# Expert-pass row ring moved into the attention row buffer with twenty slots, and scatter signalling merged into one DMA semaphore

A Trainium2 kernel in raw Bass, reviewed for correctness before it was run.

## The reference

~~~python
import numpy as np
import jax
import jax.numpy as jnp
def _softmax(x, axis=-1):
    return jax.nn.softmax(x, axis=axis)
def _gelu(x):
    return jax.nn.gelu(x, approximate=True)
def _silu(x):
    return jax.nn.silu(x)
def _sigmoid(x):
    return jax.nn.sigmoid(x)
def _layernorm(x, axis=-1, eps=1e-05):
    m = jnp.mean(x, axis=axis, keepdims=True)
    v = jnp.var(x, axis=axis, keepdims=True)
    return (x - m) / jnp.sqrt(v + eps)
def _scatter_add(tgt, idx, src, axis=0):
    return tgt.at[idx].add(src)
def _segment_sum(src, seg, n):
    return jax.ops.segment_sum(src, seg, n)
kernel_name = 'mk_prb_d1_jaxref_r8_142960'
def setup_inputs(seed: int=0):
    np.random.seed(seed)
    _w = jnp.asarray
    def _L0_attn_setup():
        import jax, jax.numpy as jnp
        import numpy as np
        D_MODEL = 128
        LN_EPS = 1e-05
        DEN_EPS = 1e-06
        def _layer_norm(x, g, b):
            mu = jnp.mean(x, axis=-1, keepdims=True)
            var = jnp.mean(jnp.square(x - mu), axis=-1, keepdims=True)
            return (x - mu) * jax.lax.rsqrt(var + LN_EPS) * g + b
        key = jax.random.key(seed)
        ks = jax.random.split(key, 7)
        s = 1.0 / np.sqrt(D_MODEL)
        x = jax.random.normal(ks[0], (4, 256, D_MODEL), dtype=jnp.float32)
        qkv_w = jax.random.uniform(ks[1], (D_MODEL, 3 * D_MODEL), jnp.float32, -s, s)
        qkv_b = jax.random.uniform(ks[2], (3 * D_MODEL,), jnp.float32, -s, s)
        gate_w = jax.random.uniform(ks[3], (D_MODEL, D_MODEL), jnp.float32, -s, s)
        gate_b = jax.random.uniform(ks[4], (D_MODEL,), jnp.float32, -s, s)
        ln_g = jnp.ones((D_MODEL,), jnp.float32)
        ln_b = jnp.zeros((D_MODEL,), jnp.float32)
        return {'x': x, 'qkv_w': qkv_w, 'qkv_b': qkv_b, 'gate_w': gate_w, 'gate_b': gate_b, 'ln_g': ln_g, 'ln_b': ln_b}
    _L0_attn_in = _L0_attn_setup()
    def _L0_ffn_setup():
        import jax, jax.numpy as jnp
        import numpy as np
        B, T, D, E, FF, K = (4, 128, 128, 8, 256, 2)
        SINKHORN_ITERS = 3
        def _sinkhorn(log_alpha, iters=SINKHORN_ITERS):
            for _ in range(iters):
                log_alpha = log_alpha - jax.nn.logsumexp(log_alpha, axis=-1, keepdims=True)
                log_alpha = log_alpha - jax.nn.logsumexp(log_alpha, axis=-2, keepdims=True)
            gates = jnp.exp(log_alpha)
            return gates / (jnp.sum(gates, axis=-1, keepdims=True) + 1e-08)
        key = jax.random.key(seed)
        ks = jax.random.split(key, 7)
        scale = 0.02
        return {'x': jax.random.normal(ks[0], (B, T, D), dtype=jnp.float32), 'router_w': jax.random.normal(ks[1], (E, D), dtype=jnp.float32) * scale, 'router_b': jnp.zeros((E,), dtype=jnp.float32), 'temperature': jnp.ones((1,), dtype=jnp.float32) * 0.5, 'wg': jax.random.normal(ks[2], (E, D, FF), dtype=jnp.float32) * scale, 'wp': jax.random.normal(ks[3], (E, D, FF), dtype=jnp.float32) * scale, 'wo': jax.random.normal(ks[4], (E, FF, D), dtype=jnp.float32) * scale}
    _L0_ffn_in = _L0_ffn_setup()
    _d = {'L0_attn_x': _L0_attn_in['x'], 'L0_attn_qkv_w': _L0_attn_in['qkv_w'], 'L0_attn_qkv_b': _L0_attn_in['qkv_b'], 'L0_attn_gate_w': _L0_attn_in['gate_w'], 'L0_attn_gate_b': _L0_attn_in['gate_b'], 'L0_attn_ln_g': _L0_attn_in['ln_g'], 'L0_attn_ln_b': _L0_attn_in['ln_b'], 'L0_ffn_router_w': _L0_ffn_in['router_w'], 'L0_ffn_router_b': _L0_ffn_in['router_b'], 'L0_ffn_temperature': _L0_ffn_in['temperature'], 'L0_ffn_wg': _L0_ffn_in['wg'], 'L0_ffn_wp': _L0_ffn_in['wp'], 'L0_ffn_wo': _L0_ffn_in['wo']}
    _x0 = _d['L0_attn_x']
    _d['L0_attn_x'] = jax.random.normal(jax.random.fold_in(jax.random.key(seed), 1), (8, 1024, 128), dtype=_x0.dtype)
    del _x0
    return _d
def reference(L0_attn_x, L0_attn_qkv_w, L0_attn_qkv_b, L0_attn_gate_w, L0_attn_gate_b, L0_attn_ln_g, L0_attn_ln_b, L0_ffn_router_w, L0_ffn_router_b, L0_ffn_temperature, L0_ffn_wg, L0_ffn_wp, L0_ffn_wo):
    def _L0_attn_ref(x, qkv_w, qkv_b, gate_w, gate_b, ln_g, ln_b):
        import jax, jax.numpy as jnp
        import numpy as np
        D_MODEL = 128
        LN_EPS = 1e-05
        DEN_EPS = 1e-06
        def _layer_norm(x, g, b):
            mu = jnp.mean(x, axis=-1, keepdims=True)
            var = jnp.mean(jnp.square(x - mu), axis=-1, keepdims=True)
            return (x - mu) * jax.lax.rsqrt(var + LN_EPS) * g + b
        B, T, D = x.shape
        xn = _layer_norm(x, ln_g, ln_b)
        qkv = xn @ qkv_w + qkv_b
        q, k, v = jnp.split(qkv, 3, axis=-1)
        gate = jax.nn.sigmoid(xn @ gate_w + gate_b)
        k = k * gate
        q = jax.nn.elu(q) + 1.0
        k = jax.nn.elu(k) + 1.0
        attn = jnp.einsum('btd,bsd->bts', q, k)
        mask = jnp.tril(jnp.ones((T, T), dtype=attn.dtype))
        attn = attn * mask
        out_num = jnp.einsum('bts,bsd->btd', attn, v)
        k_cumsum = jnp.cumsum(k, axis=1)
        out_den = jnp.sum(q * k_cumsum, axis=-1, keepdims=True) + DEN_EPS
        return out_num / out_den
    def _L0_ffn_ref(x, router_w, router_b, temperature, wg, wp, wo):
        import jax, jax.numpy as jnp
        import numpy as np
        B, T, D, E, FF, K = (4, 128, 128, 8, 256, 2)
        SINKHORN_ITERS = 3
        def _sinkhorn(log_alpha, iters=SINKHORN_ITERS):
            for _ in range(iters):
                log_alpha = log_alpha - jax.nn.logsumexp(log_alpha, axis=-1, keepdims=True)
                log_alpha = log_alpha - jax.nn.logsumexp(log_alpha, axis=-2, keepdims=True)
            gates = jnp.exp(log_alpha)
            return gates / (jnp.sum(gates, axis=-1, keepdims=True) + 1e-08)
        temp = jnp.maximum(temperature, 0.1)
        scores = (jnp.einsum('btd,ed->bte', x, router_w) + router_b) / temp
        gates = _sinkhorn(scores)
        topk_vals, topk_idx = jax.lax.top_k(gates, K)
        topk_gates = topk_vals / (jnp.sum(topk_vals, axis=-1, keepdims=True) + 1e-08)
        g = jax.nn.relu(jnp.einsum('btd,edf->btef', x, wg))
        p = jnp.einsum('btd,edf->btef', x, wp)
        all_out = jnp.einsum('btef,efd->bted', g * p, wo)
        gathered = jnp.take_along_axis(all_out, topk_idx[..., None], axis=2)
        expert_out = jnp.sum(gathered * topk_gates[..., None], axis=2)
        return x + expert_out
    x = L0_attn_x
    xn = _layernorm(x, axis=-1)
    x = x + _L0_attn_ref(xn, L0_attn_qkv_w, L0_attn_qkv_b, L0_attn_gate_w, L0_attn_gate_b, L0_attn_ln_g, L0_attn_ln_b) + _L0_ffn_ref(xn, L0_ffn_router_w, L0_ffn_router_b, L0_ffn_temperature, L0_ffn_wg, L0_ffn_wp, L0_ffn_wo)
    return x
_drawn_inputs = setup_inputs
def setup_inputs(seed=0):
    import zlib
    import numpy as np
    out = dict(_drawn_inputs(seed))
    spreads = {'L0_attn_ln_g': (1.0, 0.6), 'L0_attn_ln_b': (0.0, 0.691), 'L0_ffn_router_b': (0.0, 0.8)}
    factors = {'L0_attn_gate_w': 64.0,
     'L0_attn_gate_b': 64.0,
     'L0_ffn_router_w': 8.0,
     'L0_ffn_wg': 8.0,
     'L0_ffn_wp': 8.0,
     'L0_ffn_wo': 8.0,
     'L0_attn_qkv_w': 3.398,
     'L0_attn_qkv_b': 5.718}
    for name, (base, spread) in spreads.items():
        noise = np.random.default_rng([zlib.crc32(name.encode()), seed]).standard_normal(out[name].shape)
        drawn = base * np.exp(spread * noise) if base else spread * noise
        out[name] = jnp.asarray(drawn.astype(out[name].dtype))
    for name, factor in factors.items():
        out[name] = (out[name] * factor).astype(out[name].dtype)
    return out
~~~

## The kernel before

This version passed the check below.

Parts that the change does not touch are left out, as marked.

~~~python
from contextlib import ExitStack
import concourse.bass as bass
from concourse import mybir
F32 = mybir.dt.float32
F32R = mybir.dt.float32r
BF16 = mybir.dt.bfloat16
I32 = mybir.dt.int32
U32 = mybir.dt.uint32
ALU = mybir.AluOpType
ACT = mybir.ActivationFunctionType
AX_X = mybir.AxisListType.X
LN_EPS = 1e-5
DEN_EPS = 1e-6
GATE_EPS = 1e-8
SINKHORN_ITERS = 3
TEMP_MIN = 0.1
BIG = 4.0
def sparse_block_kernel(nc, x, qkv_w, qkv_b, gate_w, gate_b, ln_g, ln_b,
                        router_w, router_b, temperature, wg, wp, wo, out):
    P = nc.NUM_PARTITIONS
    B, T, D = x.shape
    E, _, FF = wg.shape
    C = T // P
    NT = B * C
    G = 4
    GW = G * P
    NG = NT // G
    GB = C // G
    D1 = D + 1
    FB = FF // P
    NTOK = NT * P
    K = E - 1
    K2 = 2 * K
    W = 2 * P
    NBLOCK = NT // 2 + K - 1
    PAIRS = (NT - K + 1) // 2
    SINGLES = NT + K - 1 - 2 * PAIRS
    NE = PAIRS + SINGLES
    NB = 10
    AHEAD = 2
    LEAD = 6
    SOON = 52
    PACK = 8
    NPACK = -(-NE // PACK)
    BASE, Z = slice(0, D), slice(D, 2 * D)
    GATE_UP, TOKEN, GATE_LOW, SLOT_UP = range(2 * D, 2 * D + 4)
    ROW_UP, ROW = 2 * D + 2, 2 * D + 4
    NOWHERE = 2 * NBLOCK * W
    LV, V1 = E + D1, slice(E, E + D1)
    HIGH, LOW, DOWN = slice(0, 2 * FF), slice(2 * FF, 4 * FF), slice(4 * FF, 4 * FF + FB * D)
    W_EXPERT = DOWN.stop
    assert D == P and C == 8 and GB == 2 and FB == 2 and K * NT <= 512
    x_view = x.rearrange("b (c p) d -> b p c d", p=P)
    out_rows = out.rearrange("b t d -> (b t) d")
    by_lower = nc.dram_tensor("by_lower", ((NBLOCK + 1) * W, ROW), F32).ap()
    by_upper = nc.dram_tensor("by_upper", ((NBLOCK + 1) * W, ROW_UP), F32).ap()
    FIRST_PASS = [*range(LEAD), *range(PAIRS, NE), *range(LEAD, PAIRS)]
    def listed(n):
        return FIRST_PASS[n] if n < NE else n - NE
    def width(n):
        return 1 + (listed(n) < PAIRS)
# ... lines 62 to 65 left out
    def gone_after(n):
        return 16 * sum(width(m) for m in range(n % NB, n + 1, NB))
    with ExitStack() as ctx:
        def sb(name, shape, dt=F32):
            return ctx.enter_context(nc.sbuf_tensor(name, shape, dt))
        def sem(name):
            return ctx.enter_context(nc.semaphore(name))
        def steps(names):
            return [sem(name) for name in names.split()]
        rows = sb("rows", [P, NT, ROW])
        with ExitStack() as late:
            def last_use(name, shape, dt=F32):
                return late.enter_context(nc.sbuf_tensor(name, shape, dt))
            with nc.sbuf_tensor("w_plain", [P, 2, 4 * FF], F32) as w_plain:
                pass
            w_now = last_use("w_now", [P, 2, 4 * FF], F32R)
            row = last_use("row", [P, NB, 2, ROW])
            with nc.sbuf_tensor("xT_plain", [P, 2, W], F32) as xT_plain:
                pass
            xT_high = last_use("xT_high", [P, 2, W], F32R)
        with nc.sbuf_tensor("z_split", [P, NT, P], F32R) as z_split:
            pass
        zT = sb("zT", [P, NT, P])
        ident = sb("ident", [P, P])
        ones = sb("ones", [P, P])
        causal = sb("causal", [P, P])
        minus = sb("minus", [P, P])
        blank = sb("blank", [P, ROW])
        with nc.sbuf_tensor("w_high", [P, 4 * D], F32R) as w_high:
            pass
        w_raw = sb("w_raw", [P, 4 * D])
        w_in = sb("w_in", [P, 4 * D])
        with nc.sbuf_tensor("w_low", [P, 4 * D], F32R) as w_low:
# ... lines 99 to 114 left out
        with nc.sbuf_tensor("w_split", [P, E, W_EXPERT], F32R) as w_split:
            pass
        with nc.sbuf_tensor("w_first", [P, E * W_EXPERT - NT * LV], F32), nc.sbuf_tensor("lv", [P, NT, LV], F32) as lv:
# ... lines 118 to 190 left out
        pair_part = rB[0:1].rearrange("o t e -> o (t e)")[:, 0:2 * NE * (K - 1)]\
            .rearrange("o (a n k) -> o a n k", a=2, k=K - 1)
        assert 500 >= 2 * NE * (K - 1) and 700 >= 500 + 2 * SINGLES * (K + 1) and 2 * K * NT >= 700 + 2 * SINGLES * (K - 1)
        spare = rA[0:1].rearrange("o t e -> o (t e)")
        entry_cls = spare[:, 0:2 * NPACK * PACK].rearrange("o (a n) -> o a n", a=2)
# ... lines 196 to 198 left out
        single_cls, single_tile, change = (
            spare[:, at:at + 2 * SINGLES].rearrange("o (a n) -> o a n", a=2) for at in (400, 430, 460))
        assert 4 * NPACK * PACK <= 200 and 2 * NE <= 100 and 2 * SINGLES <= 30
        powers = sb("powers", [1, PACK])
        packed = sb("packed", [1, 2 * NPACK])
# ... lines 204 to 207 left out
        with ExitStack() as early:
            def first(name, shape, dt=F32):
                return early.enter_context(nc.sbuf_tensor(name, shape, dt))
# ... lines 211 to 219 left out
            state = first("state", [P, C, D1])
            den = first("den", [P, G])
            rden = first("rden", [P, G])
        xT_low = sb("xT_low", [P, 2, W], F32R)
        relu = sb("relu", [P, 2, FB * W])
        hT = sb("hT", [P, 3, FB, W])
        w_whole = sb("w_whole", [P, E, 2 * FF])
        psum = ctx.enter_context(nc.psum_tensor("psum", [P, 8, 512], F32))
        x_in = [sem(f"x_in{b}") for b in range(B)]
        (v_loaded, w_loaded, const_ready, lower_cleared, upper_cleared, scattered_soon, scattered_late, arrived) = steps(
            "v_loaded w_loaded const_ready lower_cleared upper_cleared scattered_soon scattered_late arrived")
        (rw_loaded, rw_pe, rw_step, w_scaled, w_summed, w_sum_saved, w_step) = steps(
            "rw_loaded rw_pe rw_step w_scaled w_summed w_sum_saved w_step")
        (stat_step, var_ready, sqrt_out, scale_ready, z_act, z_dve, z_pool, zT_ready, zT_act, zT_dve, base_done) = steps(
            "stat_step var_ready sqrt_out scale_ready z_act z_dve z_pool zT_ready zT_act zT_dve base_done")
        lv_ready = [sem(f"lv_ready{g}") for g in range(NG)]
        (v_biased, w_lv_ready, lv_act, lv_dve) = steps("v_biased w_lv_ready lv_act lv_dve")
        ew_loaded = [sem(f"ew_loaded{e}") for e in range(E)]
        (route_dve, route_act, route_pe) = steps("route_dve route_act route_pe")
        (projections_rounded, projections_divided, z_rounded, z_divided) = steps(
            "projections_rounded projections_divided z_rounded z_divided")
        (g_ready, k_ready, q_ready, th_done, kg_done, ek_done, eq_done, kp_done, qp_done) = steps(
            "g_ready k_ready q_ready th_done kg_done ek_done eq_done kp_done qp_done")
        (a_ready, a_masked, kt_ready, kt_saved, s_ready, s_saved, o_ready, den_step, row_done,
         o_half, half_step, o_chunk, chunk_step) = steps(
            "a_ready a_masked kt_ready kt_saved s_ready s_saved o_ready den_step row_done "
            "o_half half_step o_chunk chunk_step")
        (whole_loaded, w_rounded, w_divided, class_counted, pack_ready, gate_step, gates_summed, gates_inverted) = steps(
            "whole_loaded w_rounded w_divided class_counted pack_ready gate_step gates_summed gates_inverted")
        row_in = [sem(f"row_in{q}") for q in range(NB)]
        row_out = [sem(f"row_out{q}") for q in range(NB)]
        (row_turned, xT_rounded, xT_ready, w_copied, g_up, u_up, relu_done, h_done, wo_done,
         y_saved, landed) = steps(
            "row_turned xT_rounded xT_ready w_copied g_up u_up relu_done h_done wo_done y_saved landed")
        WQ, WK, WG, WV = (slice(i * D, (i + 1) * D) for i in range(4))
        REST = slice(0, 3 * D)
        EARLY = 3
        SPLIT = EARLY + 2
        NCONST = 10 + 4 + 6 + 1
        FREED_BY = [((e + 1) * W_EXPERT - E * W_EXPERT + NT * LV - 1) // (G * LV) for e in range(E)]
        SPLIT_AFTER = {3: 0, 4: 1, 6: 2, 8: 3, 10: 4, 13: 5}
        assert all(n > FREED_BY[e] for n, e in SPLIT_AFTER.items()) and FREED_BY[E - 1] == NG - 1
        BLOCKS = [(0, C), (C, 2 * C)] + [(t0, t0 + 2 * C) for t0 in range(2 * C, NT, 2 * C)]
        block_of = {t // G: k for k, block in enumerate(BLOCKS) for t in range(*block)}
        ACT_Z, DVE_Z, POOL_Z = (0, 1, 3, 5, 8, 11, 13), (6, 14), (2, 4, 7, 9, 10, 12, 15)
        ACT_ZT, DVE_ZT = (0, 1, 2, 3, 4, 6, 7, 8, 9, 14, 13, 12), (5, 11, 10, 15)
        ACT_LV, DVE_LV = (0, 1, 2, 3, 5, 7, 8, 9, 10, 13, 12, 14, 15), (4, 6, 11)
        TURN_ORDER = (0, 1, 2, 3, 4, 5, 6, 7, 8, 9, 11, 10, 14, 13, 12, 15)
        TURN_BANKS = ((0, 3, 6, 9, 14, 15), (1, 4, 7, 11, 13), (2, 5, 8, 10, 12))
        LV_BANKS = ((0, 2, 4, 6, 8, 11, 13, 14), (1, 3, 5, 7, 9, 10, 12, 15))
# ... lines 270 to 272 left out
        lv_before = {g: line[i] for line in LV_BANKS for i, g in enumerate(line[1:])}
        assert all(sorted(sum(lines, ())) == list(range(NG)) for lines in (
            (ACT_Z, DVE_Z, POOL_Z), (ACT_ZT, DVE_ZT), (ACT_LV, DVE_LV), TURN_BANKS, LV_BANKS))
        SHIFTED, TOKEN_MAX, DIAG, COL_SHIFTED = 14, 15, 19, 20
        ROUND = 5
        def col_summed(s):
            return COL_SHIFTED + ROUND * s + 1
        RANKED_STEP = col_summed(SINKHORN_ITERS - 1) + 14
        MEMBER_STEP = RANKED_STEP + 4
        TILE_SUM_STEP = MEMBER_STEP + 1
        CLASS_STEP = TILE_SUM_STEP + 4
        PLACED_STEP = CLASS_STEP + 2
        SLOTS_STEP = PLACED_STEP + 3
        WIDE_STEP = SLOTS_STEP + 9
        TABLES_STEP = WIDE_STEP + 43
        ROUTE_BANK = 2
        COUNT = slice(K * NT, K * NT + K2)
        SOON_COUNT = slice(K * NT + K2, K * NT + K2 + 1)
        WIDE = slice(464, 464 + 6 * (K + 1))
        LAST_BANKS = (6, 7, 3, 4)
        PLACES = [(0, ROUTE_BANK), (1, 4)]
# ... lines 294 to 299 left out
        def bank_q(n):
            return 1 if n <= EARLY else 2
        PE_COL_MAX, PE_COL_SPREAD, PE_COL_SUM = 1, 2, 3
        PE_COUNTS = PE_COL_SUM + SINKHORN_ITERS
        PE_CLASSES = PE_COUNTS + 1
        PE_SLOTS = PE_CLASSES + 1
        PE_WIDE = PE_SLOTS + 1
        def states_before(n):
            return (C - 1) * (n // GB) + G * (n % GB)
        def turn_of(n):
            return n // NB + 1
        def pack_reader(engine):
            packs = {}
            def expert(a, i):
                at = listed(a * NE + i)
                k = a * NPACK + at // PACK
                if k not in packs:
                    _, (packs[k],) = nc.values_load_multi_w_load_instructions(
                        packed_no[:, k:k + 1], engines=[engine], min_val=0, max_val=E ** PACK - 1, bass_reorder=False,
                        skip_runtime_bounds_check_because="eight class numbers below 8 in base 8")
                return (packs[k] >> (3 * (at % PACK))) & (E - 1)
            return expert
        block = ctx.enter_context(nc.Block())
        @block.sync
        def _(sp):
            for b in range(B):
                sp.dma_start(rows[:, b * C:(b + 1) * C, BASE], x_view[b]).then_inc(x_in[b], 16)
            def load_expert(e):
                sp.dma_start(w_expert[:, e, LOW][:, 0:FF], wg[e]).then_inc(ew_loaded[e], 16)
                sp.dma_start(w_expert[:, e, LOW][:, FF:2 * FF], wp[e]).then_inc(ew_loaded[e], 16)
                sp.dma_start(w_expert[:, e, DOWN].rearrange("p (b d) -> p b d", b=FB),
                             wo[e].rearrange("(b p) d -> p b d", p=P)).then_inc(ew_loaded[e], 16)
            load_expert(0)
            sp.wait_ge(const_ready, NCONST)
            sp.dma_start(by_lower.rearrange("(n p) r -> p n r", p=P),
                         blank[:].unsqueeze(1).to_broadcast([P, 2 * (NBLOCK + 1), ROW])).then_inc(lower_cleared, 16)
            sp.dma_start(by_upper.rearrange("(n p) r -> p n r", p=P),
                         blank[:, 0:ROW_UP].unsqueeze(1).to_broadcast([P, 2 * (NBLOCK + 1), ROW_UP])).then_inc(upper_cleared, 16)
            def load_row(n, source, columns):
                q, tiles = n % NB, width(n)
                if n >= NB:
                    sp.wait_ge(row_out[q], gone_after(n - NB))
                first = sp.value_load(row_tile[:, n // NE, listed(n):listed(n) + 1], min_val=0, max_val=2 * NBLOCK)
                if n == 0:
                    sp.wait_ge(q_ready, NG - 1)
                if n < LEAD:
                    sp.wait_ge(arrived, sp.value_load(lead_need[:, n:n + 1], min_val=1, max_val=2))
                if n == LEAD:
                    sp.wait_ge(arrived, 2)
                if NE <= n < NE + PAIRS:
                    sp.wait_ge(landed, sp.value_load(need_no[:, n - NE:n - NE + 1], min_val=1, max_val=NE))
                if n == NE + PAIRS:
                    sp.wait_ge(landed, NE)
                sp.dma_start(row[:, q, 0:tiles, 0:columns],
                             source.rearrange("(t p) r -> p t r", p=P)[:, bass.ds(first, tiles), :]).then_inc(row_in[q], 16)
            for e in range(1, E - 1):
                sp.wait_ge(o_ready, FREED_BY[e] + 1)
                load_expert(e)
            sp.wait_ge(route_dve, TABLES_STEP)
            for n in range(LEAD):
                load_row(n, by_lower, ROW)
            sp.wait_ge(o_chunk, G)
            sp.dma_start(w_whole[:, :, 0:FF], wg.rearrange("e p f -> p e f")).then_inc(whole_loaded, 16)
            sp.dma_start(w_whole[:, :, FF:2 * FF], wp.rearrange("e p f -> p e f")).then_inc(whole_loaded, 16)
            for n in range(LEAD, NE):
                if n == LEAD + 4:
                    load_expert(E - 1)
                load_row(n, by_lower, ROW)
            for n in range(NE, 2 * NE):
                load_row(n, by_upper, ROW_UP)
        @block.gpsimd
        def _(pool):
            pool.memset(ones[:], 1.0).then_inc(const_ready, 1)
            pool.memset(ident[:], 0.0).then_inc(const_ready, 1)
            pool.memset(minus[:], -1.0 / P).then_inc(const_ready, 1)
            pool.memset(minus_one[:], -1.0).then_inc(const_ready, 1)
            pool.memset(causal[:], 1.0).then_inc(const_ready, 1)
            pool.memset(ones_h[:], 1.0).then_inc(const_ready, 1)
            pool.memset(tile_h[:], float(W)).then_inc(const_ready, 1)
            pool.memset(before_h[:], 1.0).then_inc(const_ready, 1)
            pool.memset(before_class[:], 1.0).then_inc(const_ready, 1)
            def count_up(target, pattern, base, per_partition=0):
                return pool.iota(target, pattern=pattern, base=base, channel_multiplier=per_partition,
                                 allow_small_or_imprecise_dtypes=True).then_inc(const_ready, 1)
            count_up(rank[:], [[-1, E]], E)
            count_up(class_no[:], [[1, K]], 0)
            count_up(rows[:, :, TOKEN].bitcast(U32), [[P, NT]], 0, 1)
            pool.memset(blank[:], 0.0).then_inc(const_ready, 1)
            pool.memset(lv[:, :, LV - 1], 1.0).then_inc(const_ready, 1)
            pool.wait_ge(const_ready, NCONST - 7)
            pool.affine_select(out=ident[:], in_=ident[:], compare_op=ALU.not_equal, fill=1.0, base=0,
                               pattern=[[-1, P]], channel_multiplier=1).then_inc(const_ready, 1)
            pool.affine_select(out=causal[:], in_=causal[:], compare_op=ALU.is_ge, fill=0.0, base=0,
                               pattern=[[1, P]], channel_multiplier=-1).then_inc(const_ready, 1)
            pool.affine_select(out=before_h[:], in_=before_h[:], compare_op=ALU.is_ge, fill=0.0, base=-1,
                               pattern=[[1, P]], channel_multiplier=-1).then_inc(const_ready, 1)
            pool.affine_select(out=before_class[:], in_=before_class[:], compare_op=ALU.is_ge, fill=0.0, base=-1,
                               pattern=[[1, K2]], channel_multiplier=-1).then_inc(const_ready, 1)
            count_up(blank[:, TOKEN:TOKEN + 1].bitcast(U32), [[1, 1]], NOWHERE)
            count_up(blank[:, SLOT_UP:SLOT_UP + 1].bitcast(U32), [[1, 1]], NOWHERE)
            pool.wait_ge(const_ready, NCONST - 1)
            pool.memset(before_class[0:K, K:K2], 0.0).then_inc(const_ready, 1)
            pool.wait_ge(v_loaded, 16 * 4)
            pool.wait_ge(const_ready, NCONST)
            pool.tensor_scalar(b_wide[:], ones[:], b_col[:], 1.0 / P, ALU.mult, ALU.mult)
            pool.tensor_scalar(w_in[:, WV], w_raw[:, WV], g_col[:], None, ALU.mult).then_inc(w_scaled, 1)
# ... lines 406 to 415 left out
            normalise(2)
            pool.wait_ge(w_loaded, 16 * 4)
            pool.tensor_scalar(w_in[:, REST], w_raw[:, REST], g_col[:], None, ALU.mult).then_inc(w_scaled, 1)
            pool.tensor_scalar(bias_row[:, REST], bias_row[:, REST], 1.0 / P, None, ALU.mult).then_inc(w_step, 1)
# ... lines 420 to 433 left out
            for k in range(PACK):
                pool.memset(powers[:, k:k + 1], float(E ** k)).then_inc(pack_ready, 1)
            def table(target, pattern, base):
                pool.iota(target, pattern=pattern, base=base, channel_multiplier=0,
                          allow_small_or_imprecise_dtypes=True).then_inc(pack_ready, 1)
# ... lines 439 to 453 left out
            for n in range(NG):
                for t in range(n * G, (n + 1) * G):
                    last = pool.tensor_scalar(rows[:, t, BASE], rows[:, t, BASE], r1p[:, t:t + 1],
                                              base_off[:, t:t + 1], ALU.mult, ALU.add)
                last.then_inc(base_done, 1)
# ... lines 459 to 476 left out
            gate(pool.tensor_tensor(gate_scale, gate_scale, root2[:], ALU.mult))
            pool.tensor_tensor(second_low, second_low, top1, ALU.add)
            gate(pool.tensor_tensor(gate_scale, gate_scale, root2[:], ALU.mult))
            pool.tensor_tensor(rows[:, :, GATE_LOW], first_low, gate_scale, ALU.mult)
            gate(pool.tensor_tensor(rows[:, :, GATE_UP], second_low, gate_scale, ALU.mult))
            pool.wait_ge(lower_cleared, 16)
            pool.wait_ge(route_dve, SLOTS_STEP)
            for n in range(NG):
                for t in range(n * G, (n + 1) * G):
                    pool.wait_ge(row_done, t + 1)
                    pool.indirect_dma_start(by_lower, bass.IndirectOffsetOnAxis(ap=slot_u[:, t:t + 1], axis=0),
                                            rows[:, t, :], None)\
                        .then_inc(scattered_soon if t < SOON else scattered_late, 16)
                    if t == SOON:
                        pool.wait_ge(scattered_soon, 16 * SOON)
                        pool.sem_inc(arrived, 1)
            pool.wait_ge(scattered_late, 16 * (NT - SOON))
            pool.sem_inc(arrived, 1)
            last_upper = pool.to_reg(NBLOCK * W - 1)
            last_token = pool.to_reg(NTOK - 1)
            pool.wait_ge(upper_cleared, 16)
            for n in range(NE):
                q = n % NB
                for k in range(width(n)):
                    pool.wait_ge(y_saved, tiles_before(n) + k + 1)
                    pool.indirect_dma_start(by_upper, bass.IndirectOffsetOnAxis(
                        ap=row[:, q, k, SLOT_UP:SLOT_UP + 1].bitcast(U32), axis=0),
                        row[:, q, k, 0:ROW_UP], None, bounds_check=last_upper, oob_is_err=False)\
                        .then_inc(row_out[q], 16)
                if n >= AHEAD:
                    pool.wait_ge(row_out[(n - AHEAD) % NB], gone_after(n - AHEAD))
                    pool.sem_inc(landed, 1)
            for n in range(NE - AHEAD, NE):
                pool.wait_ge(row_out[n % NB], gone_after(n))
                pool.sem_inc(landed, 1)
            for n in range(NE, 2 * NE):
                q = n % NB
                for k in range(width(n)):
                    pool.wait_ge(y_saved, tiles_before(n) + k + 1)
                    pool.indirect_dma_start(out_rows, bass.IndirectOffsetOnAxis(
                        ap=row[:, q, k, TOKEN:TOKEN + 1].bitcast(U32), axis=0),
                        row[:, q, k, BASE], None, bounds_check=last_token, oob_is_err=False)\
                        .then_inc(row_out[q], 16)
            for n in range(2 * NE - NB, 2 * NE):
                pool.wait_ge(row_out[n % NB], gone_after(n))
        @block.scalar
        def _(act):
            act.dma_start(rw_raw[:], router_w).then_inc(rw_loaded, 16)
            act.dma_start(rb[:], router_b.partition_broadcast(P)).then_inc(rw_loaded, 16)
            act.dma_start(temp[:], temperature.partition_broadcast(P)).then_inc(rw_loaded, 16)
            act.dma_start(g_col[:], ln_g.rearrange("(p a) -> p a", a=1)).then_inc(v_loaded, 16)
            act.dma_start(b_col[:], ln_b.rearrange("(p a) -> p a", a=1)).then_inc(v_loaded, 16)
            act.dma_start(w_raw[:, WV], qkv_w[:, 2 * D:3 * D]).then_inc(v_loaded, 16)
            act.dma_start(bias_row[:, WV], qkv_b[2 * D:3 * D].partition_broadcast(P)).then_inc(v_loaded, 16)
            def save_zT(g):
                act.wait_ge(zT_ready, TURN_ORDER.index(g) + 1)
                act.activation(zT[:, g * G:(g + 1) * G, :], psum[:, turn_bank[g], :].rearrange("p (g t) -> p g t", g=G),
                               ACT.Identity, bias=ones[:, 0:1]).then_inc(zT_act, 1)
            def root(k):
                t0, t1 = BLOCKS[k]
                act.wait_ge(var_ready, k + 1)
                act.activation(sq[:, :, t0:t1], va[:, :, t0:t1], ACT.Sqrt).then_inc(sqrt_out, 1)
            act.wait_ge(const_ready, NCONST)
            act.activation(rden[:, 0:1], ones[:, 0:1], ACT.Sqrt)
            def normalise(g):
                act.wait_ge(scale_ready, block_of[g] + 1)
                for t in range(g * G, (g + 1) * G):
                    last = act.activation(rows[:, t, Z], rows[:, t, BASE], ACT.Identity,
                                          bias=z_off[:, t:t + 1], scale=rs[:, 1, t:t + 1])
                last.then_inc(z_act, 1)
# ... lines 547 to 551 left out
            root(0)
            act.dma_start(w_raw[:, 0:2 * D], qkv_w[:, 0:2 * D]).then_inc(w_loaded, 16)
            act.dma_start(w_raw[:, WG], gate_w).then_inc(w_loaded, 16)
            normalise(0)
            act.dma_start(bias_row[:, 0:2 * D], qkv_b[0:2 * D].partition_broadcast(P)).then_inc(w_loaded, 16)
            act.dma_start(bias_row[:, WG], gate_b.partition_broadcast(P)).then_inc(w_loaded, 16)
            normalise(1)
            root(1)
# ... lines 560 to 617 left out
            def save_state(n, c):
# ... lines 619 to 622 left out
                if b > 0:
                    act.wait_ge(o_ready, GB * (b - 1) + (1 if cb + 1 < G else 2))
                act.activation(state[:, cb + 1, :], psum[:, 5, 0:D1], ACT.Copy).then_inc(s_saved, 1)
            def round_expert(e):
# ... lines 627 to 739 left out
        def _(dve):
# ... lines 741 to 1106 left out
            def lead_waits():
                soon_to = bounds[:, 2, 0]
                link(dve.tensor_tensor(soon_len[:], soon_to[:, 1:], soon_to[:, 0:K], ALU.subtract))
                link(dve.tensor_tensor(soon_end[:], pairs_to[:, 0, 0:K], soon_len[:], ALU.add))
                link(dve.tensor_tensor(soon_more[:], soon_end[:, 1:], soon_end[:, 0:K - 1], ALU.subtract))
                link(dve.tensor_tensor(lead_part[:], in_later[:, 0, 0:LEAD], soon_more[:].unsqueeze(1)
                                       .to_broadcast([1, LEAD, K - 1]), ALU.mult))
                link(dve.tensor_reduce(lead_sum[:], lead_part[:], AX_X, ALU.add))
                link(dve.scalar_tensor_tensor(lead_late[:], lead_sum[:], soon_end[:, 0:1], pair_at[:, 0:LEAD],
                                              ALU.add, ALU.is_le))
                link(dve.tensor_scalar(lead_need[:], lead_late[:], 1.0, None, ALU.add))
            def entry_numbers():
                link(dve.tensor_tensor(shifted, entry_cls.rearrange("o a (r k) -> o (a r) k", k=PACK),
                                       powers[:].unsqueeze(1).to_broadcast([1, 2 * NPACK, PACK]), ALU.mult))
                link(dve.tensor_reduce(packed[:], shifted, AX_X, ALU.add))
                step(dve.tensor_copy(packed_no[:], packed[:]))
                link(dve.tensor_tensor(pair_part[:, 0, entry_pairs], in_later[:, 1, entry_pairs],
                                       pair_len[:].unsqueeze(1).to_broadcast([1, PAIRS, K - 1]), ALU.mult))
                link(dve.tensor_reduce(need[:], pair_part[:, 0, entry_pairs], AX_X, ALU.add))
                link(dve.tensor_scalar(need_first[:], need[:], pair_end[:, 0:1], float(LEAD), ALU.add, ALU.max))
                link(dve.tensor_scalar(need_no[:], need_first[:], float(SINGLES), None, ALU.add))
                assert chain[0] == TABLES_STEP, chain[0] - TABLES_STEP
            def divide_expert(e):
                dve.wait_ge(w_rounded, e + 1)
                dve.tensor_tensor(w_split[:, e, LOW], w_expert[:, e, LOW], w_split[:, e, HIGH].bitcast(F32), ALU.subtract)\
                   .then_inc(w_divided, 1)
            TABLES = {5: class_lengths, 6: pair_places, 8: single_places, 9: choose_singles, 10: lead_waits, 11: entry_numbers}
            for n in range(EARLY, NG):
                if n == EARLY:
                    finish(n - 1)
                else:
                    finish_half(n - 1, 0)
                    if n == EARLY + 1:
# ... lines 1140 to 1169 left out
            def product(n):
# ... lines 1171 to 1174 left out
                if width(n) == 1:
                    dve.tensor_tensor(hT[:, n % 3, :, 0:P], relu[:, n % 2, 0:FF].rearrange("p (f t) -> p f t", f=FB),
                                      psum[:, 2 * (n % 2), FF:2 * FF].rearrange("p (f t) -> p f t", f=FB), ALU.mult)\
                       .then_inc(h_done, 1)
                    return
                dve.tensor_tensor(hT[:, n % 3].rearrange("p f t -> p (f t)"), relu[:, n % 2],
                                  psum[:, 2 * (n % 2) + 1, :], ALU.mult).then_inc(h_done, 1)
            def save_y(n):
                dve.wait_ge(wo_done, n + 1)
                by = (GATE_LOW, GATE_UP)[n // NE]
                for k in range(width(n)):
                    target = row[:, n % NB, k, BASE]
                    dve.scalar_tensor_tensor(target, psum[:, 4 + n % 2, k * D:(k + 1) * D],
                                             row[:, n % NB, k, by:by + 1], target, ALU.mult, ALU.add)\
                       .then_inc(y_saved, 1)
            for a in range(2):
                n0 = a * NE
                rest_xT(n0)
                rest_xT(n0 + 1)
                for i in range(-2, NE - 1):
                    n = n0 + i
                    if a == 0 and i == LEAD + 15:
                        divide_expert(E - 1)
                    if i + 2 < NE:
# ... lines 1199 to 1204 left out
        def _(pe):
            pe.wait_ge(rw_loaded, 16 * 3)
            pe.wait_ge(const_ready, NCONST)
            pe.transpose(psum[:, 3, 0:E], rw_raw[:], ident[0:E, 0:E]).then_inc(rw_pe, 1)
            def wait_zT(g):
                if g in DVE_ZT:
                    pe.wait_ge(zT_dve, DVE_ZT.index(g) + 1)
                else:
                    pe.wait_ge(zT_act, ACT_ZT.index(g) + 1)
            def wait_lv(g):
                if g in DVE_LV:
                    pe.wait_ge(lv_dve, DVE_LV.index(g) + 1)
                else:
                    pe.wait_ge(lv_act, ACT_LV.index(g) + 1)
            def turn_z(g):
                if g in ACT_Z:
                    pe.wait_ge(z_act, ACT_Z.index(g) + 1)
                elif g in DVE_Z:
                    pe.wait_ge(z_dve, DVE_Z.index(g) + 1)
                else:
                    pe.wait_ge(z_pool, POOL_Z.index(g) + 1)
                if g in turned_before:
# ... lines 1227 to 1243 left out
            pe.matmul(psum[:, 1, 0:D], b_wide[:], w_raw[:, WV], start=True, stop=False)
            pe.matmul(psum[:, 1, 0:D], minus[:], w_in[:, WV], start=False, stop=True).then_inc(w_summed, 1)
            pe.wait_ge(rw_step, 5)
            pe.wait_ge(w_lv_ready, 1)
# ... lines 1248 to 1252 left out
            pe.matmul(psum[:, 7, REST], b_wide[:], w_raw[:, REST], start=True, stop=False)
            pe.matmul(psum[:, 7, REST], minus[:], w_in[:, REST], start=False, stop=True).then_inc(w_summed, 1)
            logits_values(2)
            turn_z(4)
# ... lines 1257 to 1282 left out
            def project(n, what):
                def product(target, w):
                    if n < SPLIT:
                        return pe.matmul(target, w_in[:, w], group(n), start=True, stop=True)
# ... lines 1287 to 1340 left out
            def route_maxima():
                pe.wait_ge(route_dve, TOKEN_MAX)
                pe.transpose(psum[0:NT, ROUTE_BANK, 0:P], v64[:], ident[:]).then_inc(route_pe, 1)
            def route_spread():
                pe.wait_ge(route_dve, DIAG)
# ... lines 1346 to 1470 left out
                add_state(n, 3)
                out_chunk(n, 3)
            def turn_row(n):
                pe.wait_ge(row_in[n % NB], 16 * turn_of(n))
                if n >= 2:
                    pe.wait_ge(xT_ready, n - 1)
                else:
                    pe.wait_ge(row_done, NT - G + n + 1)
                for k in range(width(n)):
                    last = pe.transpose(psum[:, 6 + n % 2, k * P:(k + 1) * P], row[:, n % NB, k, Z], ident[:])
                last.then_inc(row_turned, 1)
            def up(n):
                pe.wait_ge(w_copied, n + 1)
                pe.wait_ge(xT_ready, n + 1)
                if n >= 2:
                    pe.wait_ge(h_done, n - 1)
                if n == 1:
                    pe.wait_ge(row_done, NT - 1)
                if width(n) == 1:
                    for half, signal in enumerate((g_up, u_up)):
                        for f in range(FB):
                            at = half * FF + f * P
                            last = pe.matmul(psum[:, 2 * (n % 2), at:at + P], w_plain[:, n % 2, at:at + P],
                                             xT_plain[:, n % 2, 0:P], start=True, stop=True)
                        last.then_inc(signal, 1)
                    return
                x_high, x_low = xT_high[:, n % 2, :], xT_low[:, n % 2, :]
                for half, signal in enumerate((g_up, u_up)):
                    for f in range(FB):
                        at = half * FF + f * P
                        high, low = w_now[:, n % 2, at:at + P], w_now[:, n % 2, 2 * FF + at:2 * FF + at + P]
                        target = psum[:, 2 * (n % 2) + half, f * W:(f + 1) * W]
                        pe.matmul(target, high, x_high, start=True, stop=False)
                        pe.matmul(target, high, x_low, start=False, stop=False)
                        last = pe.matmul(target, low, x_high, start=False, stop=True)
                    last.then_inc(signal, 1)
            def down(n, number):
# ... lines 1508 to 1513 left out
                for k in range(width(n)):
                    for f in range(FB):
                        weights = w_down[:, bass.ds(number, 1), f * D:(f + 1) * D].rearrange("p a d -> p (a d)")
                        last = pe.matmul(psum[:, 4 + n % 2, k * D:(k + 1) * D], hT[:, n % 3, f, k * P:(k + 1) * P],
                                         weights, start=(f == 0), stop=(f == FB - 1))
                last.then_inc(wo_done, 1)
            for e in range(E - 1):
# ... lines 1521 to 1537 left out
_INS = ["L0_attn_x", "L0_attn_qkv_w", "L0_attn_qkv_b", "L0_attn_gate_w", "L0_attn_gate_b", "L0_attn_ln_g",
        "L0_attn_ln_b", "L0_ffn_router_w", "L0_ffn_router_b", "L0_ffn_temperature", "L0_ffn_wg", "L0_ffn_wp",
        "L0_ffn_wo"]
def kernel(**inputs):
# ... lines 1542 to 1546 left out
    for name in _INS:
        a = np.ascontiguousarray(inputs[name])
        arrays["in_" + name] = a
        args.append(nc.dram_tensor("in_" + name, a.shape, mybir.dt.from_np(a.dtype), kind="ExternalInput").ap())
    shape = arrays["in_L0_attn_x"].shape
    out = nc.dram_tensor("out", shape, F32, kind="ExternalOutput").ap()
# ... lines 1553 to 1556 left out
~~~

## The change

After its rows have been scattered to `by_lower`, the large `rows` buffer is idle, so the expert passes take it over as a ring of twenty two-tile slots, twice as deep as before. The first six entries load before every scatter is done, so they keep a small buffer of their own, `lead_row`, over `zT`. The two scatter semaphores and the `arrived` relay become one DMA semaphore, `scattered`. The sync engine waits on it directly, at 16·52 or 16·64, as computed in `lead_need`.

~~~diff
--- before.py
+++ after.py
@@ -35,9 +35,9 @@
     NBLOCK = NT // 2 + K - 1
     PAIRS = (NT - K + 1) // 2
     SINGLES = NT + K - 1 - 2 * PAIRS
     NE = PAIRS + SINGLES
-    NB = 10
+    NB = 20
     AHEAD = 2
     LEAD = 6
     SOON = 52
     PACK = 8
@@ -48,9 +48,9 @@
     NOWHERE = 2 * NBLOCK * W
     LV, V1 = E + D1, slice(E, E + D1)
     HIGH, LOW, DOWN = slice(0, 2 * FF), slice(2 * FF, 4 * FF), slice(4 * FF, 4 * FF + FB * D)
     W_EXPERT = DOWN.stop
-    assert D == P and C == 8 and GB == 2 and FB == 2 and K * NT <= 512
+    assert 2 * NB <= NT and D == P and C == 8 and GB == 2 and FB == 2 and K * NT <= 512
     x_view = x.rearrange("b (c p) d -> b p c d", p=P)
     out_rows = out.rearrange("b t d -> (b t) d")
     by_lower = nc.dram_tensor("by_lower", ((NBLOCK + 1) * W, ROW), F32).ap()
     by_upper = nc.dram_tensor("by_upper", ((NBLOCK + 1) * W, ROW_UP), F32).ap()
@@ -78,9 +78,9 @@
                 return late.enter_context(nc.sbuf_tensor(name, shape, dt))
             with nc.sbuf_tensor("w_plain", [P, 2, 4 * FF], F32) as w_plain:
                 pass
             w_now = last_use("w_now", [P, 2, 4 * FF], F32R)
-            row = last_use("row", [P, NB, 2, ROW])
+            lead_row = last_use("lead_row", [P, LEAD, 2, ROW])
             with nc.sbuf_tensor("xT_plain", [P, 2, W], F32) as xT_plain:
                 pass
             xT_high = last_use("xT_high", [P, 2, W], F32R)
         with nc.sbuf_tensor("z_split", [P, NT, P], F32R) as z_split:
@@ -225,10 +225,10 @@
         hT = sb("hT", [P, 3, FB, W])
         w_whole = sb("w_whole", [P, E, 2 * FF])
         psum = ctx.enter_context(nc.psum_tensor("psum", [P, 8, 512], F32))
         x_in = [sem(f"x_in{b}") for b in range(B)]
-        (v_loaded, w_loaded, const_ready, lower_cleared, upper_cleared, scattered_soon, scattered_late, arrived) = steps(
-            "v_loaded w_loaded const_ready lower_cleared upper_cleared scattered_soon scattered_late arrived")
+        (v_loaded, w_loaded, const_ready, lower_cleared, upper_cleared, scattered) = steps(
+            "v_loaded w_loaded const_ready lower_cleared upper_cleared scattered")
         (rw_loaded, rw_pe, rw_step, w_scaled, w_summed, w_sum_saved, w_step) = steps(
             "rw_loaded rw_pe rw_step w_scaled w_summed w_sum_saved w_step")
         (stat_step, var_ready, sqrt_out, scale_ready, z_act, z_dve, z_pool, zT_ready, zT_act, zT_dve, base_done) = steps(
             "stat_step var_ready sqrt_out scale_ready z_act z_dve z_pool zT_ready zT_act zT_dve base_done")
@@ -307,8 +307,13 @@
         def states_before(n):
             return (C - 1) * (n // GB) + G * (n % GB)
         def turn_of(n):
             return n // NB + 1
+        def row(n):
+            if n < LEAD:
+                return lead_row[:, n]
+            at = 2 * ((n - LEAD) % NB)
+            return rows[:, at:at + 2, :]
         def pack_reader(engine):
             packs = {}
             def expert(a, i):
                 at = listed(a * NE + i)
@@ -342,16 +347,16 @@
                 first = sp.value_load(row_tile[:, n // NE, listed(n):listed(n) + 1], min_val=0, max_val=2 * NBLOCK)
                 if n == 0:
                     sp.wait_ge(q_ready, NG - 1)
                 if n < LEAD:
-                    sp.wait_ge(arrived, sp.value_load(lead_need[:, n:n + 1], min_val=1, max_val=2))
+                    sp.wait_ge(scattered, sp.value_load(lead_need[:, n:n + 1], min_val=16 * SOON, max_val=16 * NT))
                 if n == LEAD:
-                    sp.wait_ge(arrived, 2)
+                    sp.wait_ge(scattered, 16 * NT)
                 if NE <= n < NE + PAIRS:
                     sp.wait_ge(landed, sp.value_load(need_no[:, n - NE:n - NE + 1], min_val=1, max_val=NE))
                 if n == NE + PAIRS:
                     sp.wait_ge(landed, NE)
-                sp.dma_start(row[:, q, 0:tiles, 0:columns],
+                sp.dma_start(row(n)[:, 0:tiles, 0:columns],
                              source.rearrange("(t p) r -> p t r", p=P)[:, bass.ds(first, tiles), :]).then_inc(row_in[q], 16)
             for e in range(1, E - 1):
                 sp.wait_ge(o_ready, FREED_BY[e] + 1)
                 load_expert(e)
@@ -482,27 +487,24 @@
             pool.wait_ge(lower_cleared, 16)
             pool.wait_ge(route_dve, SLOTS_STEP)
             for n in range(NG):
                 for t in range(n * G, (n + 1) * G):
+                    if t == SOON:
+                        pool.wait_ge(scattered, 16 * SOON)
                     pool.wait_ge(row_done, t + 1)
                     pool.indirect_dma_start(by_lower, bass.IndirectOffsetOnAxis(ap=slot_u[:, t:t + 1], axis=0),
                                             rows[:, t, :], None)\
-                        .then_inc(scattered_soon if t < SOON else scattered_late, 16)
-                    if t == SOON:
-                        pool.wait_ge(scattered_soon, 16 * SOON)
-                        pool.sem_inc(arrived, 1)
-            pool.wait_ge(scattered_late, 16 * (NT - SOON))
-            pool.sem_inc(arrived, 1)
+                        .then_inc(scattered, 16)
             last_upper = pool.to_reg(NBLOCK * W - 1)
             last_token = pool.to_reg(NTOK - 1)
             pool.wait_ge(upper_cleared, 16)
             for n in range(NE):
                 q = n % NB
                 for k in range(width(n)):
                     pool.wait_ge(y_saved, tiles_before(n) + k + 1)
                     pool.indirect_dma_start(by_upper, bass.IndirectOffsetOnAxis(
-                        ap=row[:, q, k, SLOT_UP:SLOT_UP + 1].bitcast(U32), axis=0),
-                        row[:, q, k, 0:ROW_UP], None, bounds_check=last_upper, oob_is_err=False)\
+                        ap=row(n)[:, k, SLOT_UP:SLOT_UP + 1].bitcast(U32), axis=0),
+                        row(n)[:, k, 0:ROW_UP], None, bounds_check=last_upper, oob_is_err=False)\
                         .then_inc(row_out[q], 16)
                 if n >= AHEAD:
                     pool.wait_ge(row_out[(n - AHEAD) % NB], gone_after(n - AHEAD))
                     pool.sem_inc(landed, 1)
@@ -513,10 +515,10 @@
                 q = n % NB
                 for k in range(width(n)):
                     pool.wait_ge(y_saved, tiles_before(n) + k + 1)
                     pool.indirect_dma_start(out_rows, bass.IndirectOffsetOnAxis(
-                        ap=row[:, q, k, TOKEN:TOKEN + 1].bitcast(U32), axis=0),
-                        row[:, q, k, BASE], None, bounds_check=last_token, oob_is_err=False)\
+                        ap=row(n)[:, k, TOKEN:TOKEN + 1].bitcast(U32), axis=0),
+                        row(n)[:, k, BASE], None, bounds_check=last_token, oob_is_err=False)\
                         .then_inc(row_out[q], 16)
             for n in range(2 * NE - NB, 2 * NE):
                 pool.wait_ge(row_out[n % NB], gone_after(n))
         @block.scalar
@@ -1113,9 +1115,9 @@
                                        .to_broadcast([1, LEAD, K - 1]), ALU.mult))
                 link(dve.tensor_reduce(lead_sum[:], lead_part[:], AX_X, ALU.add))
                 link(dve.scalar_tensor_tensor(lead_late[:], lead_sum[:], soon_end[:, 0:1], pair_at[:, 0:LEAD],
                                               ALU.add, ALU.is_le))
-                link(dve.tensor_scalar(lead_need[:], lead_late[:], 1.0, None, ALU.add))
+                link(dve.tensor_scalar(lead_need[:], lead_late[:], 16.0 * (NT - SOON), 16.0 * SOON, ALU.mult, ALU.add))
             def entry_numbers():
                 link(dve.tensor_tensor(shifted, entry_cls.rearrange("o a (r k) -> o (a r) k", k=PACK),
                                        powers[:].unsqueeze(1).to_broadcast([1, 2 * NPACK, PACK]), ALU.mult))
                 link(dve.tensor_reduce(packed[:], shifted, AX_X, ALU.add))
@@ -1182,11 +1184,11 @@
             def save_y(n):
                 dve.wait_ge(wo_done, n + 1)
                 by = (GATE_LOW, GATE_UP)[n // NE]
                 for k in range(width(n)):
-                    target = row[:, n % NB, k, BASE]
+                    target = row(n)[:, k, BASE]
                     dve.scalar_tensor_tensor(target, psum[:, 4 + n % 2, k * D:(k + 1) * D],
-                                             row[:, n % NB, k, by:by + 1], target, ALU.mult, ALU.add)\
+                                             row(n)[:, k, by:by + 1], target, ALU.mult, ALU.add)\
                        .then_inc(y_saved, 1)
             for a in range(2):
                 n0 = a * NE
                 rest_xT(n0)
@@ -1476,9 +1478,9 @@
                     pe.wait_ge(xT_ready, n - 1)
                 else:
                     pe.wait_ge(row_done, NT - G + n + 1)
                 for k in range(width(n)):
-                    last = pe.transpose(psum[:, 6 + n % 2, k * P:(k + 1) * P], row[:, n % NB, k, Z], ident[:])
+                    last = pe.transpose(psum[:, 6 + n % 2, k * P:(k + 1) * P], row(n)[:, k, Z], ident[:])
                 last.then_inc(row_turned, 1)
             def up(n):
                 pe.wait_ge(w_copied, n + 1)
                 pe.wait_ge(xT_ready, n + 1)
~~~

## The check

The check is the build for the chip, then a run in the instruction-level simulator with its race detector on. The run must end, and the outputs must be finite and agree with the reference within bounds. The ways it can end:

A. it passes
B. a data race: two accesses to the same memory (SBUF, PSUM or DRAM) that nothing orders, a PSUM bank conflict among them
C. a semaphore race: a wait that different increments can meet, or an increment or clear that is not ordered with a wait and can change what the wait sees
D. deadlock or hang: instructions wait on each other for ever, whether the build finds the cycle, the simulator stops, or the run times out
E. NaN or inf turns up in an output or on the way
F. wrong values: finite, but they differ from the reference by more than the check allows
G. a read of memory that was never written or still holds another tile's data, or an access out of bounds
H. the build refuses the kernel: no space, an operand or instruction that the hardware rules do not allow, or a check of the builder such as low-precision accumulation
I. the chip stops the program with an error

## The review, before the run

Constants: NT = 64, K = 7, PAIRS = 29, SINGLES = 12, NE = 41, NB = 20, LEAD = 6, SOON = 52.

**`rows` used again while scatters read it.** The highest risk is a load into `rows` while a scatter still reads from it. Entries 0 to 5 go to `lead_row`. The first load into `rows` is entry 6, behind `sp.wait_ge(scattered, 16 * NT)`. That value is the total of all 64 scatters, so every source read has ended. Each scatter waited `row_done`, so the visible attention, normalise and base accesses to `rows` precede it. SP has also passed `TABLES_STEP`, which closes the routing writes to `SLOT_UP`. The ring takes tiles 0 to 39 of 64, as the new assert requires.

**Slot against semaphore phase.** The slot is `(n - LEAD) % NB`, while the semaphores use `n % NB`. Entry n and entry n-20 share both once n-20 ≥ 6. Entries 20 to 25 wait on lead entries 0 to 5 and take slots 14 to 19 for the first time, which is safe. Entry 26 reuses slot 0 after `gone_after(6)`. `turn_of`, `gone_after` and the final drain over entries 62 to 81 all follow NB.

**The merged semaphore.** SP may wait for 832 while scatters 52 to 63 are adding to the same semaphore. The Trainium skill's DMA page warns that DMAs in flight on one semaphore can fill each other's counts. Here Pool runs `if t == SOON: pool.wait_ge(scattered, 16 * SOON)` before it issues scatter 52. No increment beyond the first 52 scatters can exist until all 52 have landed, so 832 has one meaning. 1024 is the grand total. The old order issued scatter 52 before its wait and needed two semaphores; the new order does not.

**`lead_need`.** `lead_late` is 0 or 1, so 192·x + 832 gives 832 or 1024. Both lie within the `value_load` bounds and are exact in fp32.

**Overlay on `zT`.** `w_now` takes bytes 0 to 8192. `lead_row` takes 12480 bytes, to 20672, so entries 0 to 5 keep their old addresses. `xT_high` moves down to 20672–22720, which is `zT` groups 10 and 11. Its first use follows the load gated by `q_ready >= NG - 1` and then the `row_done` waits in `turn_row`. Everything stays inside the 32768 bytes of `zT`, so SBUF use does not grow.

**Orderings the shorter ring gave by accident.** This place deserves the least trust. With ten slots, load 41 waited for entry 31 to leave. Now it waits only for entry 21, so `landed >= need_no` carries the DRAM order on `by_upper` for early upper pairs. An upper pair of class c needs all lower pairs of classes up to c and all singles. The code forms `pair_end[0]` plus the later lengths, takes the maximum with LEAD, and adds SINGLES. This matches `FIRST_PASS`: six pairs, twelve singles, then the remaining pairs. `landed` rises in entry order after the full `row_out` count. Upper singles wait for all 41. The definitions of `in_later` and `pair_len` are not shown, but the same `in_later` form serves `lead_waits`.

`load_expert(E - 1)` has no wait of its own. It still follows entry 6's wait on all scatters, hence the last `o_chunk`.

**Deadlock.** The deeper ring only loosens waits. Scatters 0 to 51 do not depend on Pool's new wait position, and entry 6 waited for all scatters before as well.

**Build.** `row(n)` yields [P, 2, ROW]. Every visible use drops one index and keeps its old shape, and `bitcast` on such slices is already in use. A leftover `row[...]` in hidden lines would fail the build. The visible semaphores number about 148, up from about 130, against the 256 on the core that the Trainium skill's overview lists, of which some are reserved.

**Uninitialised reads and numerics.** Width-1 entries touch only tile 0. The second pass loads 258 columns and reads only `GATE_UP`, `TOKEN`, `BASE` and `Z`. The arithmetic on the data is unchanged.

Chances: A 77%, B 8%, C 6%, D 2%, E 0.5%, F 2%, G 1%, H 3%, I 0.5%.
Forecast: A.

## The result

The version passed the check. It also gave the right result on a Trainium2 chip.

## Why

The check passed, and the chip also gave the right result. What follows explains from the code why each risky place holds. No run with a part left out is shown, so every broken variant named below is not run.

**Loads into `rows` against scatters out of it.** Sixty-four indirect DMAs read `rows[:, t, :]`, and each adds 16 to `scattered`. Only entries from 6 on are loaded into `rows`, because `row(n)` returns `lead_row[:, n]` for `n < LEAD`. SP issues its loads in order, and entry 6 stands behind `sp.wait_ge(scattered, 16 * NT)`. That is 1024, the sum of all 64 increments, so no scatter is still reading. The first six entries may start at 832, with scatters 52 to 63 still open, and `lead_row` keeps them out of `rows` altogether. Those open scatters read tiles 52 to 63, and the ring takes tiles 0 to 39, so against the scatters' reads the separate buffer is a margin and not what the order hangs on.

**One semaphore with two thresholds.** A wait for 832 is sound only if 832 cannot be made up from parts of later scatters. The Trainium skill's page on DMA bandwidth and descriptors says that a DMA raises its semaphore in parts, and that two in flight on one semaphore can fill each other's counts. Pool closes this with `if t == SOON: pool.wait_ge(scattered, 16 * SOON)`, placed before the issue of scatter 52. Until all 52 earlier scatters have landed, nothing else can add to the count. The old code issued scatter 52 first and then waited. That order was harmless with `scattered_soon` and `scattered_late` apart, but kept with the single semaphore it would have made 832 ambiguous.

**The threshold itself.** `lead_late` comes from a comparison and is 0 or 1. The new line multiplies it by 16·(64 − 52) = 192 and adds 832, which gives 832 or 1024. The bounds on the `value_load` are those two numbers. Leaving the old `1.0, None, ALU.add` would have given 1 or 2, outside the new `value_load` bounds; as a wait value it would no longer have held the lead loads until the first 52 scatters had landed.

**Ring phase.** The storage slot is `(n - LEAD) % NB`, while the semaphores use `n % NB`. For entries in `rows` both repeat every 20. Entries 20 to 25 wait for lead entries 0 to 5 and take slots 14 to 19 for the first time. Entry 26 takes slot 0 again and waits on `row_out[6]` at `gone_after(6)`, the entry that held slot 0. The deepest slot ends at tile 39, inside 64, and `2 * NB <= NT` asserts it.

**The upper pass.** With ten slots, load 41 waited for entry 31 to leave; now its ring wait is for entry 21. The order on `by_upper` therefore rests more on `landed` against `need_no`, and after the pairs on `sp.wait_ge(landed, NE)`. Pool raises `landed` in entry order, each time after the full `row_out` count.

**The overlay.** By the order of allocation, the `late` tensors share the bytes of `zT`. `w_now` takes 8192 bytes and `lead_row` 12480, so the lead slots keep the addresses they had. They fall on groups 4 to 10 of `zT`, and `sp.wait_ge(q_ready, NG - 1)` precedes the first load. `xT_high` moves from groups 14 and 15 to groups 10 and 11, which are projected earlier.

**Not settled.** The lines that build `in_later` and `pair_len` are left out, so the sufficiency of `need_no` is supported by the pass on the values checked and not by a derivation here. One set of values was presumably checked; how other routings would use the slack of the longer ring is not shown.

## On a chip

The chip run did give the right result. By the Trainium skill's page on DMA bandwidth and descriptors, the engines of one DMA finish independently and an intermediate count does not say which bytes have landed. Here the wait before scatter 52 and the total of 1024 remove the dependence on that order, which rests on the code.

## The review in hindsight

The forecast was right. The step that decided it was the one on the merged semaphore: "No increment beyond the first 52 scatters can exist until all 52 have landed, so 832 has one meaning." It came from noticing that the wait had moved ahead of the issue, and not only that two names had become one. The second deciding step was to place the first load into `rows` behind the full count of 1024, and the third was to follow slot and semaphore phase through entries 20 to 26.

The review rightly named the `landed` order as the place that deserves the least trust, since the longer ring takes away a wait that used to help. Its support there is thinner than elsewhere: it matched `need_no` to `FIRST_PASS` in outline and marked that `in_later` and `pair_len` were not visible. The pass agrees with that reading but does not prove it for every routing.

No real flaw decided anything. The statement that the deeper ring only loosens waits is right for the ring, and the wait moved on Pool was treated separately, as it must be.

## What to carry to other kernels

When several DMA semaphores are merged into one with more than one threshold, check that no DMA past a threshold can be issued before that threshold is reached; a DMA's count rises in parts, so partial counts can otherwise add up to it. When a ring is moved into a buffer that served an earlier phase, find the wait for the full count of that phase's last readers and check that the first write into the buffer stands behind it. When a ring is made longer, list the orders that the old, shorter reuse wait supplied by accident and find the explicit wait that now carries each of them. If slot and semaphore indices have different offsets, count out the first entries after the wrap.
